# A change to a kernel

A Trainium2 kernel in raw Bass. Each change is traced through the code before it is run; then its result is given, and at the end why.

## The inputs

The reference program's inputs, by name, type and shape:

~~~text
L0_attn_x: float32 [4, 1024, 256]
L0_attn_qkv_w: float32 [768, 256]
L0_attn_qkv_b: float32 [768]
L0_attn_proj_w: float32 [256, 256]
L0_attn_proj_b: float32 [256]
L0_ffn_centroids: float32 [8, 256]
L0_ffn_ln_g: float32 [8, 256]
L0_ffn_ln_b: float32 [8, 256]
L0_ffn_w1: float32 [8, 1024, 256]
L0_ffn_b1: float32 [8, 1024]
L0_ffn_w2: float32 [8, 256, 1024]
L0_ffn_b2: float32 [8, 256]
~~~

## The kernel

This version passes the check below. Parts that the changes do not touch are left out, as marked.

~~~python
import concourse.bass as bass
from concourse import mybir
from contextlib import ExitStack
F32 = mybir.dt.float32
BF16 = mybir.dt.bfloat16
I32 = mybir.dt.int32
U32 = mybir.dt.uint32
ALU = mybir.AluOpType
ACT = mybir.ActivationFunctionType
AX = mybir.AxisListType
P = 128
BATCH, SEQ, DIM = 4, 1024, 256
HEADS, HD = 16, 16
NTOK = BATCH * SEQ
NT = NTOK // P
DC = DIM // P
NE, FF = 8, 1024
FC = FF // P
QH = 4
QB = HEADS // QH
NQ = BATCH * QB
KB = SEQ // P
QW = 512
NSPLIT = 3
HALF = P // 2
GH = QH // 2
MAIN = 4 * HD
EXTRA = 2 * HD
HEAD_ORDER = (0, 2, 1, 3)
SROWS = (MAIN + EXTRA, EXTRA)
RS = 3
STACK_LOADS = 14
MROWS = 3
NEG = -1.0e30
EPS = 1e-5
FULL, HALVES = NTOK // P, NE - 1
HT = P // 2
NSLOT = FULL + HALVES
REGION = NTOK + P
DUMMY_ROW = NE * REGION
G = KB
GROUPS = (4, 4, 4, 4, 8, 8)
FIRST_GROUPS = 4
FIRST_SLOTS = 8
RD = 4
COL_S, COL_B, COL_K, COL_GATE, COL_ID = range(DIM, DIM + 5)
PAYW = DIM + 5
W1C, W2C = DC * FF, FC * DIM
WCOLS = W1C + W2C
EARLY = 5
PAD_AT = 5 * W2C
LOADED = 6
INV_AT_WEIGHTS, OUT_AT_WEIGHTS = 6, 7
C_ID, C_ML, C_MR, C_LT, C_IOTA, C_RIOTA, C_IOTAP, C_BLK, C_SLOT, C_ID32, C_TRI, C_ROW, C_REST, C_HALF, C_BOTH, C_ONE, C_FIRST, C_EXPERT, C_END = (
# ... lines 55 to 58 left out
class Step:
    def __init__(self, const, reg=None, unroll=1):
        self.const, self.reg, self.unroll = const, reg, unroll
    def __add__(self, k):
        return Step(self.const + k, self.reg, self.unroll)
    def value(self):
        return self.const if self.reg is None else self.reg * self.unroll + self.const
    def within(self, total):
        return self.reg is not None or 0 <= self.const < total
    def ring(self, n):
        assert self.reg is None or self.unroll % n == 0
        return self.const % n
# ... lines 71 to 79 left out
def wait(eng, sem, step, per=1, plus=0, alone=None):
    if step.reg is None:
        if per * step.const + plus > 0:
            eng.wait_ge(sem, per * step.const + plus)
    else:
        assert per * step.const + plus > 0
        eng.wait_ge(sem, step.reg * (per * step.unroll) + (per * step.const + plus))
        if alone is not None:
            eng.sem_inc(alone, 1)
def wait_dma(eng, sems, step, count=1, alone=None):
    n = len(sems)
    slot = step.ring(n)
    if step.reg is None:
        eng.wait_ge(sems[slot], 16 * count * (step.const // n + 1))
    else:
        eng.wait_ge(sems[slot], step.reg * (16 * count * step.unroll // n) + 16 * count * (step.const // n + 1))
        if alone is not None:
# ... lines 97 to 108 stand in the diff
        def sem(name):
            return ctx.enter_context(nc.semaphore(name))
        def dram(name, shape, dt):
            return nc.dram_tensor(name, shape, dt, kind="Internal").ap()
        parts_d = dram("qk_parts", [2, NSPLIT, BATCH, HD, 2 * QB, GH * SEQ], BF16)
        pay_d = dram("payload", [DUMMY_ROW + P, PAYW], F32)
        arena = ctx.enter_context(nc.sbuf_tensor("arena", [P, NE * WCOLS], F32))
        late = EARLY * WCOLS
        w2s = arena[:, 0:NE * W2C]
        w1b = arena[:, NE * W2C:NE * W2C + W1R * W1C].rearrange("p (r n) -> p r n", r=W1R)
        v_all = arena[:, late:late + NT * DIM].rearrange("p (t n) -> p t n", t=NT)
        spare = late + NT * DIM
        o_feat = [arena[:, at:at + KB * DIM].rearrange("p (c n) -> p c n", c=DC)
# ... lines 122 to 129 stand in the diff
        s_st = [sem(f"parts_stored{i}") for i in range(NTOK // QW)]
        s_vq = sem("values_spread")
        s_oe = sem("out_evacuated")
# ... lines 133 to 137 left out
        s_nm = sem("out_normalized")
        cst = ctx.enter_context(nc.sbuf_tensor("cst", [P, C_END], F32))
        ident = cst[:, C_ID:C_ID + P]
        eps = ctx.enter_context(nc.sbuf_tensor("eps", [P, 1], F32))[:, :]
        slot_tab = ctx.enter_context(nc.sbuf_tensor("slot_tab", [1, 2, NSLOT], I32))
        s_cst = sem("consts_loaded")
        s_w = sem("second_weights_loaded")
        s_w1 = [sem(f"first_weights_loaded{i}") for i in range(W1R)]
        s_rl = [sem(f"rows_loaded{i}") for i in range(RD)]
# ... lines 147 to 159 left out
        s_pad0 = sem("pad_row_ready")
        s_pad = sem("pad_rows_written")
# ... lines 162 to 167 left out
        def place_out(sp, Q, oacc):
            b, q = divmod(Q, QB)
            if b == 0:
                for s in s_st:
                    sp.wait_ge(s, 64)
            else:
                sp.wait_ge(s_vq, QB * b)
            sp.wait_ge(s_oe, 2 * Q + 2)
            if Q >= 2:
                sp.wait_ge(s_rc, Q - 1)
            half = q % 2 * HALF
            for h in range(QH):
                sp.dma_start(o_feat[b][half + HD * h:half + HD * (h + 1), q // 2, :],
                             oacc[32 * h:32 * h + HD, :]).then_inc(s_oc, 16)
            n = P // QH
            for h in range(QH):
                sp.dma_start(den[n * h:n * (h + 1), Q % 2, 0, :],
                             oacc[32 * h + HD:32 * h + HD + 1, :].rearrange("a (m n) -> a m n", m=n)).then_inc(s_dc, 16)
        def invert_sums(dve, Q):
            dve.wait_ge(s_dc, 16 * QH * (Q + 1))
# ... lines 188 to 190 left out
        def store_inverse(sp, Q):
            sp.wait_ge(s_rc, Q + 1)
            sp.dma_start(inv_d[Q].rearrange("h (m n) -> (h m) n", m=P // QH), den[:, Q % 2, 1, :]).then_inc(s_rd, 16)
        def spread_inverse(sp, Q):
            sp.wait_ge(s_rd, 16 * (Q + 1))
            if Q >= 2:
                sp.wait_ge(s_nm, Q // 2)
            half = Q % 2 * HALF
            sp.dma_start(inv_all[half:half + HALF, :],
                         inv_d[Q].unsqueeze(1).to_broadcast([QH, HD, SEQ])).then_inc(s_rb, 16)
        def normalize_out(eng, pair):
            eng.wait_ge(s_rb, 32 * (pair + 1))
# ... lines 203 to 211 stand in the diff
                         w_exp[bass.ds(e, 1), :, 0:W1C].rearrange("a p n -> (a p) n")).then_inc(s_w1[S.ring(W1R)], 16)
        def load_first(sp):
# ... lines 214 to 249 left out
        def centre_centroids(dve, src):
            dve.wait_ge(s_cs, 1)
            dve.tensor_tensor(ctc[:, :, 0:NE], ct[:, :, :], src[:, 0:NE].unsqueeze(1).to_broadcast([P, DC, NE]), ALU.subtract).then_inc(s_cc, 1)
# ... lines 253 to 263 left out
        def weight_logits(pe, w_t, dst):
            for c in range(DC):
                for o in range(DC):
                    mm = pe.matmul(dst[:, c * NE:(c + 1) * NE], w_t[:, o, c * P:(c + 1) * P], ctc[:, o, 0:NE], start=(o == 0), stop=(o == DC - 1))
# ... lines 268 to 275 stand in the diff
                                 qs, ks, s_fix, s_stk, s_st, s_cst, started, ones3, load_first, value_bias, add_value_bias,
                                 s_bw, load_bias_rows, split_bias, w_proj_out, ctc, xl, s_cc, centroid_means, centre_centroids, bias_columns, keep_bias_columns, bias_logits,
                                 keep_bias_logits, weight_logits, keep_weight_logits, pay_d, s_pad0, s_pad,
                                 o_late, s_vq, s_oe, s_oc, s_dc, place_out, invert_sums, store_inverse, spread_inverse, normalize_out, load_early)
# ... lines 280 to 298 stand in the diff
    def rows_of(kind, part, half):
        return parts_d[kind, part, bass.ds(q // QB, 1), :, bass.ds((q % QB) * 2 + half, 1), :]
    for half in range(2):
        main, extra = half * HALF, (1 - half) * HALF
        for p in range(2):
            if step in steps:
                sp.dma_start(qs[main + 2 * HD * p:main + 2 * HD * (p + 1), r, half, :],
                             rows_of(0, p, half).rearrange("a d c n -> (a d c) n").unsqueeze(1)
                             .to_broadcast([HD, 2, GH * SEQ])).then_inc(s_stk[r], 16)
# ... lines 308 to 322 left out
def phase_project_attend(nc, x, x_feat, w_qkv, b_qk, consts, rope, parts_d, w_exp, s_w, arena, v_all, spare, cst, ident, eps,
# ... lines 324 to 327 left out
    with ExitStack() as ctx:
        def sb(name, shape, dt=F32):
            return ctx.enter_context(nc.sbuf_tensor(name, shape, dt))
        def ps(name, shape, dt=F32):
            return ctx.enter_context(nc.psum_tensor(name, shape, dt))
        def sem(name):
            return ctx.enter_context(nc.semaphore(name))
# ... lines 335 to 337 left out
        XR = 3
        cursor = {"early": 0, "spare": spare}
        def take(where, ring, width):
            at = cursor[where]
# ... lines 342 to 359 left out
        padrow = arena[:, PAD_AT:PAD_AT + PAYW]
        ds = take("spare", 2, 2 * QW).rearrange("p r (c n) -> p r c n", c=2)
# ... lines 362 to 366 left out
        s_x = [sem(f"A_x_loaded{i}") for i in range(XR)]
# ... lines 368 to 371 left out
        s_rl = sem("A_rope_loaded")
# ... lines 373 to 407 left out
        def positions(h):
            at = (h // 2) % 2 * QW
# ... lines 410 to 413 left out
        R = RS
        SUB = KB + KB // 2
        LATE = 6
        scale = float(HD) ** -0.5
# ... lines 418 to 447 left out
        s_s = sem("B_scores")
# ... lines 449 to 457 left out
        for t in (2, 6):
            banks.append([(t, t - 2, 2, 0), (t + 1, t - 2, 2, 2)])
            slots.append((KB * t, 4))
        banks.append([(2 * u + 1, 2 * u, 1, u) for u in range(4)])
        slots.append((KB + 6, 2 * KB))
        slots += [(4 * KB * c + 2, KB) for c in range(2)]
        UNITS = GH * (len(banks) + KB // 4)
        DIAG = range(11, 11 + GH * KB // 4)
        OFFS = [u for u in range(UNITS) if u not in DIAG]
        def place(u):
            if u in DIAG:
                return len(banks) + DIAG.index(u) // GH, DIAG.index(u) % GH
# ... lines 470 to 477 stand in the diff
        EXPS = exps_to[SUB]
        def score_bank(Q, s, j):
            W, n = QW - subs[s][2], SHARE[s]
            return ps_s[(EXPS * Q.const + exps_to[s] + j // n) % R][:, j % n * W:(j % n + 1) * W]
        EVAC = 1
        NM_AT = 1
        assert len(ITEM_AT) == UNITS and len(PV_AT) == SUB
        plan = []
        for gap in range(SUB * QH):
            plan += [(gap, MAXT)] * (gap == MAX_AT)
            plan += [(gap, item) for item in range(UNITS) if ITEM_AT[item] == gap]
# ... lines 489 to 497 left out
        def before(i):
# ... lines 499 to 501 left out
        def number(i, item):
            at = [e[1] for e in plan_of(i)].index(item)
# ... lines 504 to 516 left out
        def out_ring(Q):
            return o_late[:, 0, :] if Q % 2 else oacc[:, :, :].rearrange("p c n -> p (c n)")
        def wait_full(eng, i, item, alone=None):
# ... lines 520 to 526 stand in the diff
            return (i + -1, k + SUB - LATE) if k < LATE else (i, k - LATE)
        def steps(eng, emit):
            for n in range(NQ + 1):
                emit(Step(n))
        with nc.Block() as block:
            @block.sync
            def _(sp):
                def load_x(g):
                    if g < NG:
# ... lines 536 to 538 left out
                        sp.dma_start(xt[:, g % XR, :, :], x[g * QW:(g + 1) * QW, :].rearrange("(t p) n -> p t n", p=P)).then_inc(s_x[g % XR], 16)
# ... lines 540 to 566 left out
                for h in range(NH + 1):
# ... lines 568 to 578 left out
                    if 10 <= h < 14:
                        load_stack(sp, Step(1), qs, ks, parts_d, s_stk, range(4 * (h - 10), 4 * (h - 9)))
# ... lines 581 to 584 left out
                def load(Q):
                    if Q.const % QB == 0:
                        for s in s_st[Q.const // QB * 2:Q.const // QB * 2 + 2]:
                            sp.wait_ge(s, 64)
                    wait(sp, s_s, Q, QH * SUB, -QH * SUB * (R - 1))
                    load_stack(sp, Q, qs, ks, parts_d, s_stk)
# ... lines 591 to 616 stand in the diff
            @block.gpsimd
            def _(pool):
                for stack in (ks, qs):
                    pool.memset(stack[SROWS[1]:HALF, :, 1, :].bitcast(F32), 0.0).then_inc(s_fix, 1)
                pool.wait_ge(s_fix, 2)
                pool.memset(ks[SROWS[1]:SROWS[1] + MROWS, :, 1, :], 1.0).then_inc(s_fix, 1)
                pool.memset(ks[SROWS[0]:SROWS[0] + MROWS, :, 0, :], 1.0).then_inc(s_fix, 1)
# ... lines 624 to 642 left out
                def copy_values(Q):
                    if Q.within(NQ):
# ... lines 645 to 647 left out
                        pool.tensor_copy(
                            vq[:, Q.ring(R), :, :, 0:HD],
                            v_all[:, bass.ds((q // QB) * KB, KB), bass.ds((q % QB) * (QH * HD), QH * HD)]
                            .rearrange("p t (h d) -> p t h d", h=QH)).then_inc(s_vq, 1)
                copy_values(Step(0))
                def emit(i):
                    if i.const == early_at[0]:
                        for s in s_st:
                            pool.wait_ge(s, 64)
                        pool.wait_ge(s_mv, NT)
                        pool.wait_ge(s_wx, 1)
                        split_bias(pool)
                    if i.const == 3:
                        pool.memset(padrow, 0.0).then_inc(s_pad0, 1)
                        pool.wait_ge(s_pad0, 1)
                        pool.tensor_copy(padrow[:, COL_ID:COL_ID + 1].bitcast(I32), cst[:, C_IOTAP:C_IOTAP + 1].bitcast(I32)).then_inc(s_pad0, 1)
                    if i.const == 14:
# ... lines 665 to 671 stand in the diff
                            wait_free(pool, i, MAXT)
                            wait(pool, s_row, i, 32, 0)
                            pool.tensor_copy(n1[:, :], nr[:, :]).then_inc(s_n2, 1)
                            wait(pool, s_n2, i, 2, 1)
                            pool.tensor_tensor(n2[:, :], n1[:, :], cst[0:MAXR, C_REST + 1:C_REST + 2].to_broadcast([MAXR, P]),
# ... lines 677 to 691 left out
            def _(act):
# ... lines 693 to 698 left out
                def stats(t):
                    g, i = t // TG, t % TG
                    if g < NG and by_act(t):
# ... lines 702 to 707 left out
                        act.activation(junk[:, 1, :], xt[:, g % XR, i, :], ACT.Square, bias=mv[:, g % 2, i, 0:1],
                                       scale=1.0 / HD, accum_out=mv[:, g % 2, i, 1:2]).then_inc(s_sq, 1)
                def value(t):
                    g = t // TG
                    act.wait_ge(s_mv, t - t % 2 + 2)
                    act.wait_ge(s_rs, g + 1)
                    act.activation(v_all[:, t, :], ps_v[:, t % 2, :], ACT.Copy, scale=sd[:, g % 4, 1, t % TG:t % TG + 1]).then_inc(s_v, 1)
# ... lines 715 to 907 left out
            def _(pe):
# ... lines 909 to 933 left out
                def put_item(i, item):
# ... lines 935 to 941 left out
                    else:
# ... lines 943 to 949 left out
                        if item in DIAG:
                            for m in range(2):
                                for half in range(2):
                                    at = half * HALF
# ... lines 954 to 961 left out
                        for t, kb, n, at in parts:
                            for half in range(2):
                                rows = slice(half * HALF, half * HALF + MAIN)
# ... lines 965 to 990 left out
                for h in range(NH):
                    g = h // 2
                    pe.wait_ge(s_z, g + 1)
                    for c in range(2):
# ... lines 995 to 998 left out
                        at = (2 * (h % 2) + c) * P
# ... lines 1000 to 1039 left out
                def scores(Q, s, j):
# ... lines 1041 to 1050 left out
                    rows = slice(0, SROWS[0] + MROWS if half == 0 else P)
# ... lines 1052 to 1057 left out
                def pv(Q, s):
# ... lines 1059 to 1063 left out
                    if s == 0:
                        wait(pe, s_vq, Q, 1, 1)
# ... lines 1066 to 1071 left out
                def emit(i):
                    for k in range(SUB):
                        Q, s = sub_at(i, k)
                        for j in range(QH):
                            put_items(i, QH * k + j)
                            for lag in [lag for gap, lag in PV_AT if gap == QH * k + j]:
                                QV, sv = (Q, s - lag) if s >= lag else (Q + -1, s + SUB - lag)
                                if QV.within(NQ):
                                    pv(QV, sv)
# ... lines 1081 to 1089 stand in the diff
        def ps(name, shape, dt=F32):
            return ctx.enter_context(nc.psum_tensor("C_" + name, shape, dt))
        def sem(name):
            return ctx.enter_context(nc.semaphore("C_" + name))
        R = 4
        NG = len(GROUPS)
        NP = NT // 2
# ... lines 1097 to 1105 left out
        REST = NSLOT - FIRST_SLOTS
        REST_FULL = FULL - FIRST_SLOTS
        COPY_AT = FULL - 2 * RD
        xr = sb("x_rows", [P, NT, PAYW])
# ... lines 1110 to 1126 left out
        more = sb("more", [1, 2, NE, NT])
# ... lines 1128 to 1132 left out
        leap = sb("leap", [1, 2, 2 * NE])
        tri = sb("tri", [1, 2, NE, NE])
        cum = sb("cum", [1, 2, NE])
        over = sb("over", [1, 1])
        entry = sb("entry", [1, REST])
        shift = sb("shift", [1, REST])
        tables = spare_room[0:1, W2C:W2C + 4 * REST * 2 * NE].rearrange("p (j s v) -> p j s v", j=4, s=REST)
        tab, tab2 = tables[:, 3, :, :], tables[:, 0:3, :, :]
        es = sb("es", [1, 4, REST])
        own = [xr[:, :, :].rearrange("p t n -> p (t n)")[:, i * W2C:(i + 1) * W2C] for i in range(4)]
        own += [spare_room[:, i * W2C:(i + 1) * W2C] for i in range(2)]
        own += [sb("second_weights", [P, W2C])[:, :]]
        assert len(own) == HALVES
        HC = FC // 2
        zz = room[:, 0:2 * DIM].rearrange("p (r n) -> p r n", r=2)
        xT = room[:, 2 * DIM:4 * DIM].rearrange("p (r c n) -> p r c n", r=2, c=DC)
        junk = room[:, 4 * DIM + FF:4 * DIM + FF + 2 * DIM].bitcast(BF16).rearrange("p (a n) -> p a n", a=4)
        hr = room[:, 4 * DIM:4 * DIM + 2 * FF].rearrange("p (r c n) -> p r c n", r=2, c=FC)
        hid = room[:, 4 * DIM + 2 * FF:4 * DIM + 2 * FF + 2 * QW].rearrange("p (r n) -> p r n", r=2)
        y = sb("y", [P, 2, DIM])
        al = sb("al", [P, 2, 3])
        ids = sb("ids", [P, RD, 1], I32)
# ... lines 1155 to 1157 left out
        ps_x = bank[:, 2, 0:DIM].rearrange("p (c n) -> p c n", c=DC)
        ps_p = ps("ps_p", [P, R, QW])
        ps_y = [ps_p[:, i, 0:DIM] for i in range(2)]
        ps_t = [ps_p[:, 2 + i, 0:DIM].rearrange("p (k a t) -> p k a t", k=HC // 2, a=2) for i in range(2)]
        ps_k = ps("ps_k", [P, G + 1, NE])
        s_x = [sem(f"x_loaded{i}") for i in range(2 * NT // G)]
        s_pre = sem("preset")
        s_pj = sem("projected")
        s_x2 = sem("x2_pair")
        s_lg = sem("logits_pair")
        s_bn = sem("bn_stats")
# ... lines 1169 to 1181 left out
        s_id = sem("token_numbers")
# ... lines 1183 to 1187 left out
        s_zz = sem("zz")
# ... lines 1189 to 1204 left out
        def of(g):
            return slice(starts[g], starts[g + 1])
# ... lines 1207 to 1210 left out
        def expert_of(eng, S, known):
            if S.reg is not None:
                return expert(eng, S)
            if S.const not in known:
                known[S.const] = expert(eng, S)
            return known[S.const]
        def whole_table(eng, n):
            if n.const == FIRST_SLOTS - 1:
                eng.wait_ge(s_tab, 4)
        with nc.Block() as block:
# ... lines 1221 to 1235 stand in the diff
                        sp.wait_ge(s_pj, KB)
                    if e == INV_AT_WEIGHTS:
                        sp.wait_ge(s_nm, NQ // 2)
                    sp.dma_start(w2s[:, e * W2C:(e + 1) * W2C], w_exp[e][:, W1C:WCOLS]).then_inc(s_late, 16)
                sp.wait_ge(s_tab, 2)
                load_w1(sp, Step(0))
                for g in range(FIRST_GROUPS):
                    sp.wait_ge(s_sc[g], 16 * GROUPS[g])
                for S in range(2):
# ... lines 1245 to 1251 stand in the diff
                def emit(n):
                    S, W = n + 2, n + W1_AHEAD
# ... lines 1254 to 1258 left out
                    if n.reg is not None or n.const >= 0:
                        rows_of(S)
                    if W.within(NSLOT):
                        if n.reg is None and n.const == -1:
                            sp.wait_ge(s_pj, NT)
# ... lines 1264 to 1269 stand in the diff
                pool.tensor_copy(xr[:, :, COL_ID].bitcast(I32), cst[:, C_ID32:C_ID32 + NT].bitcast(I32)).then_inc(s_id, 1)
                pool.wait_ge(s_id, 1)
                for g in range(NG):
                    pool.wait_ge(s_ps, g + 1)
                    pool.wait_ge(s_sb, 4 * (g + 1))
                    pool.wait_ge(s_x2, starts[g + 1] // 2)
                    for t in range(starts[g], starts[g + 1]):
                        pool.indirect_dma_start(pay_d[:, :], bass.IndirectOffsetOnAxis(ap=posi[:, t:t + 1].bitcast(U32), axis=0),
                                                xr[:, t, :], None).then_inc(s_sc[g], 16)
                def emit(n):
                    if n.reg is None and COPY_AT <= n.const < COPY_AT + HALVES:
                        if n.const == COPY_AT:
                            for g in range(NG):
                                pool.wait_ge(s_sc[g], 16 * GROUPS[g])
                            pool.wait_ge(s_late, 16 * (NE - LOADED))
                        k = n.const - COPY_AT
                        e = expert(pool, Step(FULL + k))
                        pool.tensor_copy(own[k], w2s[:, bass.ds(e * W2C, W2C)]).then_inc(s_own, 1)
                    S = n + -1
                    if S.within(NSLOT):
# ... lines 1290 to 1293 left out
                        if is_half(S):
                            pool.indirect_dma_start(out.rearrange("t (a n) -> (t a) n", a=DC),
                                                    bass.IndirectOffsetOnAxis(ap=ids[:, S.ring(RD), :].bitcast(U32), axis=0),
                                                    res[:, S.ring(2), 0:P], None, bounds_check=DC * NTOK - 1,
                                                    oob_is_err=False).then_inc(s_out[S.ring(RD)], 16)
                        else:
                            pool.indirect_dma_start(out, bass.IndirectOffsetOnAxis(ap=ids[:, S.ring(RD), :].bitcast(U32), axis=0),
                                                    res[:, S.ring(2), :], None, bounds_check=NTOK - 1, oob_is_err=False).then_inc(s_out[S.ring(RD)], 16)
                steps(pool, emit)
                for i in range(RD):
                    pool.wait_ge(s_out[i], 16 * ((NSLOT + RD - 1 - i) // RD))
            @block.scalar
            def _(act):
                known = {}
                def roots(g):
                    act.wait_ge(s_v, tiles_by(False, starts[g + 1] // 2))
                    act.wait_ge(s_va, tiles_by(True, starts[g + 1] // 2))
                    act.activation(sd[:, 0, of(g)], mv[:, of(g), 1], ACT.Sqrt, bias=eps).then_inc(s_sd, 1)
                    if g == 0:
                        act.wait_ge(s_pre, 6)
# ... lines 1314 to 1326 stand in the diff
                        i = t % 2
                        act.activation(junk[:, i, :], xr[:, t, 0:DIM], ACT.Copy, scale=1.0 / (HD * DIM),
# ... lines 1329 to 1331 left out
                    for t in (2 * u, 2 * u + 1):
                        done = tiles_by(True, u) + t % 2 + 1
                        act.wait_ge(s_am, done)
                        act.activation(junk[:, 2 + t % 2, :], xr[:, t, 0:DIM], ACT.Square, bias=am[:, t:t + 1], scale=-1.0 / HD,
                                       accum_out=mv[:, t, 1:2]).then_inc(s_va, 1)
                    act.activation(mv[:, 2 * u:2 * u + 2, 0], am[:, 2 * u:2 * u + 2], ACT.Copy, scale=float(HD)).then_inc(s_ma, 1)
# ... lines 1338 to 1349 left out
                def turned_rows(S):
                    if S.within(NSLOT):
# ... lines 1352 to 1354 left out
                        for c in range(DC):
                            n = HT if is_half(S) else P
                            src = ps_x[:, 0, c * HT:(c + 1) * HT] if is_half(S) else ps_x[:, c, :]
                            act.activation(xT[:, S.ring(2), c, 0:n], src, ACT.Identity,
                                           bias=col[:, bass.ds(e1, 1), DC + c], scale=col[:, bass.ds(e1, 1), c]).then_inc(s_xt, 1)
# ... lines 1360 to 1364 left out
                def half_relu(S):
# ... lines 1366 to 1368 left out
                    for k in range(HC // 2):
                        for j in range(2):
                            c = HC * j + k
                            act.activation(hr[:, S.ring(2), c, 0:HT], ps_t[0][:, k, j, :], ACT.Relu,
                                           bias=col[:, bass.ds(e, 1), 2 * DC + c]).then_inc(s_r[0], 1)
                def emit(n):
# ... lines 1375 to 1378 left out
                    elif S.within(NSLOT):
# ... lines 1380 to 1382 left out
                        for c in range(HC):
                            act.activation(hr[:, S.ring(2), c, :], ps_h[0][:, c, :], ACT.Relu,
                                           bias=col[:, bass.ds(e, 1), 2 * DC + c]).then_inc(s_r[0], 1)
# ... lines 1386 to 1388 left out
                    if n.reg is None and n.const == -1:
                        normalize(n + 2)
                    if n.reg is not None or n.const != 0:
                        turned_rows(n + 1)
                    if n.reg is None and n.const == -1:
                        turned_rows(n + 2)
                        return
                    normalize(n + 2)
                    S = n
# ... lines 1398 to 1406 stand in the diff
            def _(dve):
                known = {}
                dve.tensor_copy(lt[:, 0, :], cst[:, C_LT:C_LT + P]).then_inc(s_pre, 1)
                dve.memset(lt[:, 1, :], 1.0).then_inc(s_pre, 1)
                dve.tensor_scalar(seen[:, :], cst[:, C_IOTA:C_IOTA + NE], float(REGION), float(P), ALU.mult, ALU.add).then_inc(s_pre, 1)
                dve.memset(hot[:, :, :, :], 0.0).then_inc(s_pre, 1)
                dve.memset(ends[:, 2 * NE:2 * NE + 1], float(DUMMY_ROW)).then_inc(s_pre, 1)
# ... lines 1414 to 1418 left out
                dve.tensor_copy(entry[:, 0:REST_FULL], cst[0:1, C_SLOT:C_SLOT + REST_FULL]).then_inc(s_pre, 1)
                dve.wait_ge(s_pre, 11)
# ... lines 1421 to 1429 stand in the diff
                def stats(u):
                    before = tiles_by(False, u)
                    dve.wait_ge(s_x2, u + 1)
                    if before >= R:
                        dve.wait_ge(s_v, before + 2 - R)
                    for i in range(2):
                        dve.bn_stats(st[:, (before + i) % R, :], xr[:, 2 * u + i, 0:DIM]).then_inc(s_bn, 1)
                    for i in range(2):
                        dve.wait_ge(s_bn, before + i + 1)
                        dve.bn_aggr(mv[:, 2 * u + i, :], st[:, (before + i) % R, :]).then_inc(s_v, 1)
# ... lines 1440 to 1561 left out
                def rest_table():
# ... lines 1563 to 1574 left out
                    dve.tensor_scalar(slot_tab[:, 0, F:NSLOT], es[:, 2, :], float(NE - 1), None, ALU.min).then_inc(s_tab, 1)
                    dve.wait_ge(s_t2, 24)
                    dve.tensor_tensor(es[:, 0, :], es[:, 3, :], tail0[:, 0:1].to_broadcast([1, REST]), ALU.add).then_inc(s_t2, 1)
                    dve.wait_ge(s_t2, 25)
                    dve.wait_ge(s_tab, 3)
                    dve.scalar_tensor_tensor(out=es[:, 2, :], in0=es[:, 1, :], scalar=ends[:, 0:1], in1=es[:, 0, :],
                                             op0=ALU.add, op1=ALU.min).then_inc(s_t2, 1)
                    dve.wait_ge(s_t2, 26)
# ... lines 1583 to 1591 stand in the diff
                            positions(g)
                            row_scalars(g)
                            if g == FIRST_GROUPS - 1:
# ... lines 1595 to 1599 left out
                        stats(u)
                    if u in (NP - 4, NP - 2):
                        dve.wait_ge(s_tab, 2)
# ... lines 1603 to 1612 stand in the diff
                tail(Step(0))
                stats(NP - 1)
                def copy_hidden(S):
                    dve.wait_ge(s_m1[1], S.const + 1)
                    if S.const >= FULL + 2:
                        dve.wait_ge(s_ht[1], S.const - FULL - 1)
                    dve.tensor_copy(hid[:, S.const % 2, DIM:QW], bank[:, 1, 0:DIM]).then_inc(s_hc[1], 1)
                def half_relu(S):
                    e = expert_of(dve, S, known)
                    dve.wait_ge(s_ht[1], S.const - FULL + 1)
                    dve.wait_ge(s_m2, S.const - 1)
                    for k in range(HC // 2, HC):
                        for j in range(2):
                            c = HC * j + k
                            dve.tensor_scalar(hr[:, S.ring(2), c, 0:HT], ps_t[1][:, k - HC // 2, j, :], col[:, bass.ds(e, 1), 2 * DC + c], 0.0,
                                              ALU.add, ALU.max).then_inc(s_r[1], 1)
                def add_bias(S, e):
                    r = S.ring(2)
                    if is_half(S):
                        dve.tensor_tensor(y[0:HT, r, 0:P], ps_y[r][0:HT, 0:P], b2r[0:HT, bass.ds(e * DIM, P)], ALU.add).then_inc(s_yl, 1)
                        dve.tensor_tensor(y[HT:P, r, 0:P], ps_y[r][HT:P, 0:P], b2r[HT:P, bass.ds(e * DIM + P, P)], ALU.add).then_inc(s_y, 1)
                        dve.wait_ge(s_yl, S.const - FULL + 1)
# ... lines 1635 to 1641 stand in the diff
                    else:
                        dve.tensor_copy(ids[:, S.ring(RD), :], at).then_inc(s_ids, 1)
                def emit(n):
                    whole_table(dve, n)
                    S = n
                    if is_half(S) and S.within(NSLOT):
                        copy_hidden(S)
                    elif S.within(NSLOT):
# ... lines 1650 to 1666 left out
                    if (S.reg is not None or S.const >= 0) and S.within(NSLOT):
                        e = expert_of(dve, S, known)
                        wait(dve, s_ex, S, 1, 1)
                        dve.tensor_scalar(al[:, S.ring(2), 1:2], al[:, S.ring(2), 0:1], 1.0, None, ALU.add).then_inc(s_a, 1)
                        if S.reg is not None or S.const >= RD:
                            wait_dma(dve, s_out, S + -RD)
                        keep_ids(S)
                        wait(dve, s_a, S, 2, 1)
                        dve.reciprocal(al[:, S.ring(2), 2:3], al[:, S.ring(2), 1:2]).then_inc(s_a, 1)
                        if is_half(n) and n.within(NSLOT):
# ... lines 1677 to 1683 left out
                        wait(dve, s_tl, S, 1, 1)
                        if S.reg is not None or S.const >= 2:
# ... lines 1686 to 1692 stand in the diff
                    if n.reg is None and n.const == 3:
                        rest_table()
                steps(dve, emit)
            @block.tensor
            def _(pe):
# ... lines 1698 to 1719 left out
                def half_hidden(S):
                    wait(pe, s_xt, S, DC, DC)
                    wait_dma(pe, s_w1, S)
                    for i in range(2):
# ... lines 1724 to 1727 left out
                        for c in range(DC):
                            for j in range(2):
                                at = c * FF + j * QW + i * DIM
# ... lines 1731 to 1752 left out
                for w in range(NP):
# ... lines 1754 to 1767 left out
                    for t in both:
                        for c in range(DC):
                            at = t % KB * P
# ... lines 1771 to 1775 left out
                def emit(n):
# ... lines 1777 to 1782 left out
                    elif S.within(NSLOT):
# ... lines 1784 to 1786 left out
                        for f in range(FC):
                            if f % HC == 0:
                                wait(pe, s_r[f // HC], S, HC, 0)
                            for c in range(DC):
                                at = c * FF + f * P
# ... lines 1792 to 1886 left out
~~~

## The check

Each version is built for the chip and then run in the instruction-level simulator with its race detector on. The run must end, and the outputs must be finite and agree with the reference within bounds. A version can fail by a data race, a semaphore race, a deadlock, NaN or inf, wrong values, a read of memory that it has not written, or a refusal by the build. The simulator fills memory that was never written with NaN and refuses most reads of bytes that still belong to an earlier tile. The race detector takes semaphore waits and drains, with what follows from them, as order. Queue order serves between TensorE's matmuls and transposes, except in the row-tile case below; on another engine it does not order a compute instruction's write after an earlier compute instruction's read, whatever the distance. It also counts as data races, when nothing orders them, two engines on one PSUM bank and 32-partition quadrant, reads included; two matmuls from different row tiles of one tiling mode into one bank and quadrant; and two Pool instructions in which different Q7 cores both read or both write the same 16 partitions, the cores being counted from each operand's start partition. A wait on an engine's compute instruction covers its earlier compute instructions. Most reads of SBUF or PSUM bytes last written under another tensor's name are refused, padding included.

## Change 1, to the kernel above

~~~diff
--- before.py
+++ after.py
@@ -97,12 +97,6 @@
             eng.sem_inc(alone, 1)
 def is_half(S):
     return S.reg is None and S.const >= FULL
-def wait_rows(eng, sems, S):
-    r = S.ring(RD)
-    if is_half(S):
-        eng.wait_ge(sems[r], 16 * (FULL // RD) + 32 * ((S.const - FULL) // RD + 1))
-    else:
-        wait_dma(eng, sems, S)
 def program(nc, x, x_feat, w_qkv, b_qk, b_val, w_proj, w_proj_out, b_proj, cent, w_exp, cols, b2, consts, rope, out):
     ctx = ExitStack()
     with ctx:
@@ -122,8 +116,6 @@
                   for at in [OUT_AT_WEIGHTS * W2C] + [late + b * KB * DIM for b in range(BATCH - 1)]]
         o_late = arena[:, INV_AT_WEIGHTS * W2C:(INV_AT_WEIGHTS + 1) * W2C].rearrange("p (a n) -> p a n", a=2)
         inv_all = o_late[:, 1, :]
-        x_early = arena[:, late + (BATCH - 1) * KB * DIM:late + BATCH * KB * DIM].rearrange("p (t n) -> p t n", t=KB)
-        s_xe0 = sem("first_x_rows_loaded")
         den = ctx.enter_context(nc.sbuf_tensor("out_sums", [P, 2, 2, SEQ * QH // P], F32))
         inv_d = dram("inverse_sums", [NQ, QH, SEQ], F32)
         s_late = sem("last_second_weights_loaded")
@@ -203,9 +195,6 @@
             eng.wait_ge(s_oc, 32 * QH * (pair + 1))
             b, c = divmod(pair, DC)
             eng.tensor_tensor(o_feat[b][:, c, :], o_feat[b][:, c, :], inv_all, ALU.mult).then_inc(s_nm, 1)
-        def load_early(sp):
-            sp.wait_ge(s_vq, NQ)
-            sp.dma_start(x_early[:, :, :], x[0:KB * P, :].rearrange("(t p) n -> p t n", p=P)).then_inc(s_xe0, 16)
         def load_w1(sp, S):
             e = sp.value_load(slot_tab[0:1, 0, bass.ds(S.value(), 1)], min_val=0, max_val=NE - 1)
             sp.dma_start(w1b[:, S.ring(W1R), :],
@@ -268,8 +257,16 @@
             return mm
         def keep_weight_logits(act, src):
             return act.activation(wp[:, :, DIM:DIM + NE], src.rearrange("p (c n) -> p c n", c=DC), ACT.Copy)
+        x_early = [None, None, arena[:, late + (BATCH - 1) * KB * DIM:late + BATCH * KB * DIM].rearrange("p (t n) -> p t n", t=KB)]
+        s_early = [sem(f"early_x_rows_loaded{i}") for i in range(3)]
+        def load_early(sp):
+            sp.wait_ge(s_vq, NQ)
+            for i in range(3):
+                sp.dma_start(x_early[i][:, :, :], x[i * KB * P:(i + 1) * KB * P, :].rearrange("(t p) n -> p t n", p=P)).then_inc(s_early[i], 16)
         with nc.sbuf_tensor("q_stack", [P, RS, 2, GH * SEQ], BF16) as qs, \
                 nc.sbuf_tensor("k_stack", [P, RS, 2, GH * SEQ], BF16) as ks:
+            for i, stack in enumerate((qs, ks)):
+                x_early[i] = stack[:, (NQ - RS) % RS, :, :].rearrange("p a n -> p (a n)").bitcast(F32).rearrange("p (t n) -> p t n", t=KB)
             s_stk = [sem(f"stack_loaded{i}") for i in range(RS)]
             s_fix = sem("fixed_rows_preset")
             phase_project_attend(nc, x, x_feat, w_qkv, b_qk, consts, rope, parts_d, w_exp, s_w, arena, v_all, spare, cst, ident, eps,
@@ -280,19 +277,31 @@
         col = ctx.enter_context(nc.sbuf_tensor("ffn_columns", [P, NE, 2 * DC + FC], F32))
         b2r = ctx.enter_context(nc.sbuf_tensor("ffn_bias2", [P, NE * DIM], F32))
         rows = ctx.enter_context(nc.sbuf_tensor("rows", [P, RD, PAYW], F32))
+        half_rows = ctx.enter_context(nc.sbuf_tensor("half_rows", [P, HALVES, P + PAYW - DIM], F32))
+        s_rh = [sem(f"half_rows_loaded{k}") for k in range(HALVES)]
         def load_rows(sp, S):
-            at = sp.value_load(slot_tab[0:1, 1, bass.ds(S.value(), 1)], min_val=0,
-                               max_val=DUMMY_ROW + (HT if is_half(S) else 0))
+            at = sp.value_load(slot_tab[0:1, 1, bass.ds(S.value(), 1)], min_val=0, max_val=DUMMY_ROW)
+            sp.dma_start(rows[:, S.ring(RD), :], pay_d[bass.ds(at, P), :]).then_inc(s_rl[S.ring(RD)], 16)
+        def load_half_rows(sp, k):
+            at = sp.value_load(slot_tab[0:1, 1, bass.ds(FULL + k, 1)], min_val=0, max_val=DUMMY_ROW + HT)
+            sp.dma_start(half_rows[:, k, 0:P],
+                         pay_d[bass.ds(at, HT), 0:DIM].rearrange("t (a n) -> a t n", a=DC)).then_inc(s_rh[k], 16)
+            sp.dma_start(half_rows[:, k, P:P + PAYW - DIM],
+                         pay_d[bass.ds(at, HT), DIM:PAYW].unsqueeze(0).to_broadcast([DC, HT, PAYW - DIM])).then_inc(s_rh[k], 16)
+        def row_data(S):
+            return half_rows[:, S.const - FULL, 0:P] if is_half(S) else rows[:, S.ring(RD), 0:DIM]
+        def row_scalar(S, c):
             if is_half(S):
-                sp.dma_start(rows[:, S.ring(RD), 0:HT * 2],
-                             pay_d[bass.ds(at, HT), 0:DIM].rearrange("t (a n) -> a t n", a=DC)).then_inc(s_rl[S.ring(RD)], 16)
-                sp.dma_start(rows[:, S.ring(RD), DIM:PAYW],
-                             pay_d[bass.ds(at, HT), DIM:PAYW].unsqueeze(0).to_broadcast([DC, HT, PAYW - DIM])).then_inc(s_rl[S.ring(RD)], 16)
+                return half_rows[:, S.const - FULL, c - P:c - P + 1]
+            return rows[:, S.ring(RD), c:c + 1]
+        def wait_rows(eng, S):
+            if is_half(S):
+                eng.wait_ge(s_rh[S.const - FULL], 32)
             else:
-                sp.dma_start(rows[:, S.ring(RD), :], pay_d[bass.ds(at, P), :]).then_inc(s_rl[S.ring(RD)], 16)
-        phase_route_experts(nc, x, pay_d, load_w1, load_rows, rows, s_rl, w2s, w1b, s_w1, cols, b2, cst, ident, eps, slot_tab, col, b2r,
+                wait_dma(eng, s_rl, S)
+        phase_route_experts(nc, x, pay_d, load_w1, load_rows, load_half_rows, row_data, row_scalar, wait_rows, w2s, w1b, s_w1, cols, b2, cst, ident, eps, slot_tab, col, b2r,
                             wp, bp3, ones3, xl, o_feat, arena[:, spare:NE * WCOLS], arena[:, spare - 2 * W2C:spare], s_b3, out, gate,
-                            o_late[:, 0, :], w_exp, s_late, s_nm, place_out, invert_sums, store_inverse, spread_inverse, normalize_out, x_early, s_xe0)
+                            o_late[:, 0, :], w_exp, s_late, s_nm, place_out, invert_sums, store_inverse, spread_inverse, normalize_out, x_early, s_early)
 def load_stack(sp, Q, qs, ks, parts_d, s_stk, steps=range(STACK_LOADS)):
     r, q = Q.ring(RS), Q.value()
     step = 0
@@ -470,8 +479,8 @@
             return OFFS.index(u) // GH, OFFS.index(u) % GH
         MAXT = "maxima transposed"
         MAX_AT = 5
-        ITEM_AT = (2, 6, 7, 10, 10, 15, 15, 20, 24, 24, 26, 28, 30, 32, 38, 41, 44, 44)
-        PV_AT = ((3, 2), (7, 2), (12, 3), (15, 2), (20, 3), (24, 3), (24, 2), (24, 1), (38, 3), (41, 3), (44, 3), (44, 2))
+        ITEM_AT = (1, 1, 6, 7, 11, 11, 14, 18, 18, 25, 27, 30, 30, 37, 37, 41, 43, 45)
+        PV_AT = ((3, 2), (9, 3), (13, 3), (16, 3), (24, 4), (27, 3), (32, 4), (34, 3), (38, 3), (44, 4), (47, 3), (47, 2))
         SHARE = [2 if off >= 2 * P else 1 for _, _, off in subs]
         exps = [QH // n for n in SHARE]
         exps_to = [sum(exps[:k]) for k in range(SUB + 1)]
@@ -520,7 +529,8 @@
             wait(eng, s_full, i, ITEMS, number(i, item) + 1, alone)
         def wait_free(eng, i, item, alone=None):
             wait(eng, s_free, i, ITEMS, number(i, item) + 1, alone)
-        early_at = (1, 1, 2, 2, 14, 14)
+        early_at = (1, 2, 3, 4, 5, 14)
+        W2_AT = 4
         assert len(early_at) == LOADED
         BY_POOL = NQ // 2 - 2
         def sub_at(i, k):
@@ -591,26 +601,28 @@
                 def emit(n):
                     if n.const >= 3:
                         store_inverse(sp, n.const - 3)
-                    if n.const >= 2:
-                        place_out(sp, n.const - 2, out_ring(n.const - 2))
                     if n.within(NQ):
                         wait(sp, s_n3, n, 1, 1)
                         for half in range(2):
                             sp.dma_start(qs[SROWS[half]:SROWS[half] + MROWS, n.ring(R), half, :],
                                          nm[half * MAXR // 2:(half + 1) * MAXR // 2, :]).then_inc(s_row, 16)
+                    if n.const >= 2:
+                        place_out(sp, n.const - 2, out_ring(n.const - 2))
                     if n.const == 2:
                         load_bias_rows(sp)
-                    if n.const == 4:
-                        sp.wait_ge(s_pad0, 2)
-                        for e in range(NE + 1):
-                            sp.dma_start(pay_d[e * REGION:e * REGION + P, :], padrow).then_inc(s_pad, 16)
                     if n.const >= 3:
                         spread_inverse(sp, n.const - 3)
-                    if n.const == NQ - 1:
-                        load_early(sp)
+                    if n.const in (5, 7, 9):
+                        if n.const == 5:
+                            sp.wait_ge(s_pad0, 2)
+                        for e in range(3 * (n.const - 5) // 2, 3 * (n.const - 5) // 2 + 3):
+                            sp.dma_start(pay_d[e * REGION:e * REGION + P, :], padrow).then_inc(s_pad, 16)
                     Q = n + 2
                     if Q.within(NQ):
                         load(Q)
+                    if Q.const == NQ:
+                        wait(sp, s_s, Q, QH * SUB, -QH * SUB * (R - 1))
+                        load_early(sp)
                 steps(sp, emit)
                 store_inverse(sp, NQ - 2)
                 spread_inverse(sp, NQ - 2)
@@ -665,7 +677,7 @@
                         pool.wait_ge(s_pad, 16 * (NE + 1))
                     copy_values(i + 1)
                     for k in range(SUB):
-                        if k == NM_AT + 1:
+                        if k == W2_AT:
                             for e in [e for e in range(LOADED) if early_at[e] == i.const]:
                                 pool.dma_start(arena[:, e * W2C:(e + 1) * W2C], w_exp[e][:, W1C:WCOLS]).then_inc(s_w, 16)
                         if k == NM_AT and i.within(NQ):
@@ -1081,9 +1093,9 @@
                             if Q.within(NQ):
                                 scores(Q, s, j)
                 steps(pe, emit)
-def phase_route_experts(nc, x, pay_d, load_w1, load_rows, rows, s_rl, w2s, w1b, s_w1, cols, b2, cst, ident, eps, slot_tab, col, b2r,
+def phase_route_experts(nc, x, pay_d, load_w1, load_rows, load_half_rows, row_data, row_scalar, wait_rows, w2s, w1b, s_w1, cols, b2, cst, ident, eps, slot_tab, col, b2r,
                         wp, bp3, ones3, xl, o_feat, room, spare_room, s_b3, out, gate,
-                        o_last, w_exp, s_late, s_nm, place_out, invert_sums, store_inverse, spread_inverse, normalize_out, x_early, s_xe0):
+                        o_last, w_exp, s_late, s_nm, place_out, invert_sums, store_inverse, spread_inverse, normalize_out, x_early, s_early):
     with ExitStack() as ctx:
         def sb(name, shape, dt=F32):
             return ctx.enter_context(nc.sbuf_tensor("C_" + name, shape, dt))
@@ -1221,15 +1233,14 @@
             @block.sync
             def _(sp):
                 place_out(sp, NQ - 1, o_last)
-                for h in range(2, 2 * NT // G):
+                store_inverse(sp, NQ - 1)
+                spread_inverse(sp, NQ - 1)
+                for h in range(6, 2 * NT // G):
                     t = h * G // 2
                     sp.dma_start(xr[:, t:t + G // 2, 0:DIM],
                                  x[t * P:(t + G // 2) * P, :].rearrange("(t p) n -> p t n", p=P)).then_inc(s_x[h], 16)
-                    if h == 4:
-                        store_inverse(sp, NQ - 1)
-                    if h == 5:
-                        spread_inverse(sp, NQ - 1)
                 sp.dma_start(col[:, :, :], cols).then_inc(s_fl, 16)
+                sp.wait_ge(s_x2, KB // 2)
                 sp.dma_start(b2r[:, :], b2.partition_broadcast(P)).then_inc(s_fl, 16)
                 for e in range(LOADED, NE):
                     if e == OUT_AT_WEIGHTS:
@@ -1245,7 +1256,7 @@
                     load_rows(sp, Step(S))
                 load_w1(sp, Step(1))
                 def rows_of(S):
-                    if S.within(NSLOT):
+                    if S.within(NSLOT) and not is_half(S):
                         if S.reg is not None or S.const >= RD:
                             wait(sp, s_res, S, 1, 1 - RD, alone=gate)
                         load_rows(sp, S)
@@ -1264,6 +1275,8 @@
                         else:
                             wait(sp, s_m1[1], n, 1, 1, alone=gate)
                         load_w1(sp, W)
+                    if n.reg is None and COPY_AT <= n.const < COPY_AT + HALVES:
+                        load_half_rows(sp, n.const - COPY_AT)
                 steps(sp, emit)
             @block.gpsimd
             def _(pool):
@@ -1314,13 +1327,12 @@
                     act.activation(sd[:, 1, of(g)], mv[:, of(g), 1], ACT.Sqrt, bias=eps2[:, :], scale=1.0 + EPS).then_inc(s_sd, 1)
                 def normalize(S):
                     if S.within(NSLOT):
-                        wait_rows(act, s_rl, S)
+                        wait_rows(act, S)
                         wait(act, s_tx, S, 1, -1)
                         wait(act, s_tl, S, 1, -1)
-                        row = rows[:, S.ring(RD), :]
                         n = P if is_half(S) else DIM
-                        act.activation(zz[:, S.ring(2), 0:n], row[:, 0:n], ACT.Identity, bias=row[:, COL_B:COL_B + 1],
-                                       scale=row[:, COL_S:COL_S + 1]).then_inc(s_zz, 1)
+                        act.activation(zz[:, S.ring(2), 0:n], row_data(S), ACT.Identity, bias=row_scalar(S, COL_B),
+                                       scale=row_scalar(S, COL_S)).then_inc(s_zz, 1)
                 def stats(u):
                     act.wait_ge(s_x2, u + 1)
                     for t in (2 * u, 2 * u + 1):
@@ -1398,9 +1410,9 @@
                     if is_half(S) and S.within(NSLOT):
                         half_relu(S)
                     if S.within(NSLOT):
-                        wait_rows(act, s_rl, S)
+                        wait_rows(act, S)
                         wait(act, s_res, S, 1, -1)
-                        act.activation(al[:, S.ring(2), 0:1], rows[:, S.ring(RD), COL_GATE:COL_GATE + 1], ACT.Exp,
+                        act.activation(al[:, S.ring(2), 0:1], row_scalar(S, COL_GATE), ACT.Exp,
                                        scale=-1.0).then_inc(s_ex, 1)
                 steps(act, emit)
             @block.vector
@@ -1421,9 +1433,10 @@
                 def add(u):
                     n, at = 2 * u + 1, 2 * u % R
                     two = xr[:, n - 1:n + 1, 0:DIM]
-                    before = x_early[:, n - 1:n + 1, :] if n < KB else two
+                    early = n // KB < len(x_early)
+                    before = x_early[n // KB][:, (n - 1) % KB:(n - 1) % KB + 2, :] if early else two
                     dve.wait_ge(s_pj, n + 1)
-                    dve.wait_ge(s_xe0 if n < KB else s_x[2 * n // G], 16)
+                    dve.wait_ge(s_early[n // KB] if early else s_x[2 * n // G], 16)
                     dve.tensor_tensor(two, ps_p[:, at:at + 2, 0:DIM], before, ALU.add).then_inc(s_x2, 1)
                     dve.tensor_tensor(xl[:, n - 1:n + 1, :], ps_p[:, at:at + 2, DIM:DIM + NE], xl[:, n - 1:n + 1, :],
                                       ALU.add).then_inc(s_lg, 1)
@@ -1583,9 +1596,9 @@
                     dve.tensor_tensor(slot_tab[:, 1, F:NSLOT], es[:, 2, :], shift[:, :], ALU.add).then_inc(s_tab, 1)
                 for u in range(NP):
                     add(u)
-                    if u == 2:
+                    if u == 4:
                         invert_sums(dve, NQ - 1)
-                    if u == 7:
+                    if u == 10:
                         normalize_out(dve, NQ // 2 - 1)
                     for g in range(NG - 2):
                         if u == ends_at[g] + 2:
@@ -1603,10 +1616,9 @@
                         expert_of(dve, Step((u - (NP - 4)) // 2), known)
                 def tail(S):
                     if S.within(NSLOT):
-                        row = rows[:, S.ring(RD), :]
                         wait(dve, s_zz, S, 1, 1)
                         n = P if is_half(S) else DIM
-                        dve.scalar_tensor_tensor(out=row[:, 0:n], in0=zz[:, S.ring(2), 0:n], scalar=row[:, COL_K:COL_K + 1], in1=row[:, 0:n],
+                        dve.scalar_tensor_tensor(out=row_data(S), in0=zz[:, S.ring(2), 0:n], scalar=row_scalar(S, COL_K), in1=row_data(S),
                                                  op0=ALU.mult, op1=ALU.add).then_inc(s_tl, 1)
                 dve.wait_ge(s_tab, 2)
                 dve.wait_ge(s_fl, 32)
@@ -1635,7 +1647,7 @@
                     else:
                         dve.tensor_tensor(y[:, r, :], ps_y[r], b2r[:, bass.ds(e * DIM, DIM)], ALU.add).then_inc(s_y, 1)
                 def keep_ids(S):
-                    at = rows[:, S.ring(RD), COL_ID:COL_ID + 1].bitcast(I32)
+                    at = row_scalar(S, COL_ID).bitcast(I32)
                     if is_half(S):
                         dve.scalar_tensor_tensor(out=ids[:, S.ring(RD), :], in0=at, scalar=float(DC), in1=cst[:, C_HALF:C_HALF + 1],
                                                  op0=ALU.mult, op1=ALU.add).then_inc(s_ids, 1)
@@ -1686,7 +1698,7 @@
                             wait_dma(dve, s_out, S + -2)
                         k = P if is_half(S) else DIM
                         dve.scalar_tensor_tensor(out=res[:, S.ring(2), 0:k], in0=y[:, S.ring(2), 0:k], scalar=al[:, S.ring(2), 2:3],
-                                                 in1=rows[:, S.ring(RD), 0:k],
+                                                 in1=row_data(S),
                                                  op0=ALU.mult, op1=ALU.add).then_inc(s_res, 1)
                     if n.reg is None and n.const == 2:
                         rest_counts()
~~~

### Trace

1. The hunks in order.
- `wait_rows` leaves the top level and is redefined in `program`.
- The single `x_early` and `s_xe0` become three views with `s_early[0..2]`. Views 0 and 1 lie in `qs` and `ks`, view 2 in `v_all`.
- The seven half slots get a new buffer `half_rows`, semaphores `s_rh`, and the helpers `row_data` and `row_scalar`.
- `ITEM_AT` and `PV_AT` are rescheduled. `early_at` is spread out and `W2_AT` is added.
- In the attention phase's sync queue the row stores move before `place_out`, the pad writes split over n = 5, 7, 9, and `load_early` moves to Q = 16.
- In the routing phase the x loads start at h = 6, `b2r` waits on `s_x2`, and half rows load at `COPY_AT`.
- `add` takes tiles 0 to 23 from the views. The last inversion moves to u == 4 and the last normalisation to u == 10.

2. Size and slot of the new views. One ring slot is `2 * GH * SEQ` = 4096 bf16 = 8192 bytes, which is 2048 fp32 = `KB * DIM`, so the rearrangement fits. `(NQ - RS) % RS` = 13 % 3 = 1. The last users are Q = 13 in slot 1, Q = 14 in slot 2 and Q = 15 in slot 0.

3. Is slot 1 free when `load_early` writes it? At n = 14, Q = 16, and the wait is `s_s` >= 48·16 − 96 = 48·14, so the scores of Q = 0..13 are done. `load_early` then waits `s_vq` >= 16, which covers view 2. No later `load_stack` or row store names slot 1. The fill is in order against the stack readers.

4. Do the bytes stay untouched until `add` reads them? `qs` and `ks` are opened by a `with` that closes after `phase_project_attend`, so the routing phase reads both through freed tensors. `col`, `b2r`, `rows`, `half_rows` and the `C_` tensors are allocated afterwards and can take that space. `arena` alone is 8·4096·4 = 131072 bytes and the stacks 49152. With `xr` at 33408 the sum passes the roughly 208 KiB that the Trainium skill's SBUF page calls usable, so the space must be shared.

5. Offsets from the start of `qs`, ignoring small padding:
- `qs` slot 1 is 8192–16384. `ks` starts at 24576, so its slot 1 is 32768–40960.
- `col`: 8·12·4 = 384 bytes, 0–384.
- `b2r`: 8192 bytes, 384–8576.
- `rows`: 4·261·4 = 4176 bytes, 8576–12752.
- `half_rows`: 7·133·4 = 3724 bytes, 12752–16476.
- `xr`, the first printed `sb` of the routing phase: 32·1044 = 33408 bytes, 16476–49884. Lines 1097 to 1105 before it are left out; small allocations there would shift this a little.

6. View 0 against the newcomers. `col` does not touch it. `b2r` overlaps its first 384 bytes, and `sp.wait_ge(s_x2, KB // 2)` holds that load until four pairs, tiles 0 to 7, have been added. `rows` loads after `s_sc[g]` for the first four groups, hence after 16 tiles. `half_rows` loads at n = 24 and on. The new wait fits the computed layout.

7. View 1 against `xr`. Tile t of `xr` starts at 16476 + 1044t, so view 1 spans from inside tile 15 to inside tile 23. The h = 6 load writes tile 24 at 41532, beyond 40960, and h = 7 lies further on. `add(7)` writes tile 15 at 32136–33160, over x row tile 8, which `add(4)` read earlier on the same engine; PE reuse of the four-deep `ps_p` ring would carry that order, in lines left out.

8. Does anything else write `xr` tiles 15 to 22 early? The Pool queue of the routing block opens with `pool.tensor_copy(xr[:, :, COL_ID].bitcast(I32), ...)`, one word in each of the 32 tiles. For tile 15 the word is at 16476 + 15660 + 1040 = 33176, inside view 1. Tiles 16 to 22 put words at 34220, 35264, ..., 40484, also inside. Eight words per partition of the early x rows are struck.

9. What orders that copy? No wait stands before it: the diff shows `@block.gpsimd`, `def _(pool):` and then the copy. The view 1 load increments only `s_early[1]`, whose one printed waiter is `dve.wait_ge(s_early[n // KB] ...)` in `add`. A block boundary could order engine instructions; for the load's completion, the DMA page of the Trainium skill gives the full increment as the sign that data has landed. So by `s_early[1]` the DMA write and the Pool write to those words are unordered.

10. The reading side. `add(4)` to `add(7)` read view 1 after `s_pj` and `s_early[1]`, with no printed wait on `s_id` before them. The Pool write and the VectorE read are therefore unordered as well. If the copy lands first, the words also read as bytes last written under `x_rows`, which would be refused. The Pool write meets the DMA write before that read.

11. Could a different layout save it? To clear view 1, `xr` would have to begin about 24 KiB further on, or elsewhere. The hidden lines might allocate, but nothing printed suggests that much, and the `b2r` wait agrees with the stack layout.

12. Half rows. `row_scalar` uses c − P: COL_S = 256 gives 128, COL_ID = 260 gives 132, within the width 133. Two loads give 32 on `s_rh[k]`, matching `eng.wait_ge(..., 32)`. `rows_of` skips half slots, so each `s_rl` ring counts only its 8 full loads. These agree.

13. Pads and weights. n = 5, 7, 9 give e = 0–2, 3–5, 6–8, nine stores, and Pool's wait at i = 14 is 16·9. Expert 5, whose weights land on `padrow`, still loads at i = 14 after that wait. `early_at` still has six entries.

14. Deadlock. Inversion after `add(4)` needs view 0 and 1 data and `place_out`. `store_inverse` and `spread_inverse` precede the h = 6 load, first needed at u = 12, and normalisation at u = 10 comes before it. The `b2r` wait depends on tiles 0 to 7 only. No cycle appears.

15. The schedule tuples have 18 and 12 entries, matching `UNITS` and `SUB` = 12. Their effect on slot reuse rests on lines left out.

16. Weighing. The Pool write of `COL_ID` into the freed `k_stack` slot has no order by `s_early[1]` against the early DMA, and none against VectorE's reads. This should be met at the start of the routing block as a data race. Next in rank is a refused read of overwritten bytes in `add`. A pass would need a layout that the printed allocations do not give.

Verdict before the run: it fails with a data race (chance of passing: 14 in 100).

### Result

The version read memory that it had not written, or went out of bounds.

~~~text
RuntimeError: Attempt to read data for sbuf tensor k_stack (id: 22) accessed memory that's potentially conflicting with
  - C_x_rows (line 1101, 
~~~

## Trying a fix

Steps 8 to 10 found this fault. `k_stack` is view 1, read by `add(4)`; `C_x_rows` is `xr`, whose `COL_ID` words Pool writes unordered. The message is cut after line 1101. A repair can hold that copy until `add(7)` has read the view.

~~~diff
--- before.py
+++ after.py
@@ -1281,4 +1281,5 @@
             @block.gpsimd
             def _(pool):
+                pool.wait_ge(s_x2, KB)
                 pool.tensor_copy(xr[:, :, COL_ID].bitcast(I32), cst[:, C_ID32:C_ID32 + NT].bitcast(I32)).then_inc(s_id, 1)
                 pool.wait_ge(s_id, 1)
~~~

`s_x2` at `KB` = 8 means `add(0)` to `add(7)` are done, so views 0 and 1 have been read and their loads had landed. The first scatter now waits for 16 tiles, but no printed wait in those adds depends on a scatter, so no cycle appears. The remaining risk is another early writer of `xr` in left-out lines, or a race that the refused read hid, such as the order of `add(4)` and `add(7)`. Neither looks likely. Chance of passing: 81 in 100.

The patched version stopped with an error in the simulator.

~~~text
RuntimeError: Attempt to wait on semaphore #192 C_result but uncleared and last updated by B_masked
~~~

### A second try, on top of the first

The refused read is gone; a fault that it hid shows. The message says that a wait on `C_result`, semaphore #192, meets a value last updated by `B_masked`: the number was reused uncleared. Change 1 drops `s_xe0` and adds three `s_early` and seven `s_rh`, nine more in all, against 256 on the chip. Likely, the passing kernel left enough fresh numbers, and these nine push `C_result` onto a freed one. The `s_rh` list sets this off, with `s_early`. A repair can win back nine. `s_x[0]` to `s_x[5]` are no longer used by any printed line, which frees six. The three `s_early`, spent at 16 after `add(11)`, can serve the first three half slots, whose full count becomes 48. This keeps every load's wait separate.

~~~diff
--- before.py
+++ after.py
@@ -279,5 +279,5 @@
         rows = ctx.enter_context(nc.sbuf_tensor("rows", [P, RD, PAYW], F32))
         half_rows = ctx.enter_context(nc.sbuf_tensor("half_rows", [P, HALVES, P + PAYW - DIM], F32))
-        s_rh = [sem(f"half_rows_loaded{k}") for k in range(HALVES)]
+        s_rh = s_early + [sem(f"half_rows_loaded{k}") for k in range(len(s_early), HALVES)]
         def load_rows(sp, S):
             at = sp.value_load(slot_tab[0:1, 1, bass.ds(S.value(), 1)], min_val=0, max_val=DUMMY_ROW)
@@ -297,5 +297,5 @@
         def wait_rows(eng, S):
             if is_half(S):
-                eng.wait_ge(s_rh[S.const - FULL], 32)
+                eng.wait_ge(s_rh[S.const - FULL], 48 if S.const - FULL < len(s_early) else 32)
             else:
                 wait_dma(eng, s_rl, S)
@@ -1173,5 +1173,5 @@
         ps_t = [ps_p[:, 2 + i, 0:DIM].rearrange("p (k a t) -> p k a t", k=HC // 2, a=2) for i in range(2)]
         ps_k = ps("ps_k", [P, G + 1, NE])
-        s_x = [sem(f"x_loaded{i}") for i in range(2 * NT // G)]
+        s_x = {i: sem(f"x_loaded{i}") for i in range(6, 2 * NT // G)}
         s_pre = sem("preset")
         s_pj = sem("projected")
~~~

The count of semaphores returns to that of the passing kernel, so `C_result` should again get a fresh number. The half loads start at n = 24, behind results that follow every `s_early` wait, so their increments race with none; 16 + 32 gives 48. The risks are a left-out line that uses `s_x[0]` to `s_x[5]`, an allocator that does not go by the total, and a race that both stops hid. Chance of passing: 72 in 100.

The patched version passed the check.

The pass confirms that holding the id copy ends the refused read, and that winning back nine semaphores ends the second stop; the patched version was not run on a chip. How numbers are handed out, and how many of the nine were needed, stay a guess at left-out lines. The first patch orders more than needed: scatters of groups 0 and 1 (tiles 0 to 7) now also wait for `add(7)`. Copying ids per group, each copy just before its group's scatters, should keep that overlap: in the computed layout the id words of tiles 0 to 11 lie below view 1.

## Why change 1 failed

The deciding rule, from the check, refuses a read of bytes last written under another tensor's name. Before the change no early view lay in a freed tensor: the one `x_early` was part of the live `arena`, so the unguarded copy could not touch it.

The second fault has its own rule, taken from the run: a wait is refused on a semaphore whose number was handed out again with its old count not cleared. The change takes more semaphores in all than the passing kernel did. That the shortage forced the reuse is likely; the allocator is not printed.

A chip with this layout could be harmed by the first fault too, since token numbers would replace x values that `add` sums if the copy lands between the load and the read (not run). By the second, a wait for at least a count could be met by the old value before its own increments arrive (not run).

The trace in hindsight. Steps 8 to 10 found the right copy and the right words; step 16 ranked the wrong outcome: "This should be met at the start of the routing block as a data race."

Step 10 held the right outcome: "If the copy lands first, the words also read as bytes last written under `x_rows`", where first means before the VectorE read. It left out that the copy must also land after the load; otherwise the bytes belong to `k_stack` again.

Step 9 called the two writes unordered, after itself noting that a block boundary might matter. But `load_early` is issued at n = 14, with the rest of the attention phase still to run, while the copy opens the next block. The likely order is therefore load, copy, read.

No step counted semaphores. Step 1 lists `s_early[0..2]` and `s_rh`, and step 12 checks the counts on each `s_rh[k]` and on the `s_rl` rings, not how many semaphores the program now takes.

To carry over. When early loads are parked in a freed tensor, check every write into the newly allocated tensors over those bytes, single-column copies included, for an order after the last early read of the bytes it covers, by a wait or an explicit drain, or by what follows from them. Then put load, overwrite and read in their likely order before choosing between a race and a refused read. Count the semaphores that a change adds and drops as carefully as its bytes.
